# A change to a kernel

A Trainium2 kernel in raw Bass. Each change is traced through the code before it is run; then its result is given, and at the end why.

## The inputs

From the reference program:

~~~python
kernel_name = 'mk_conv_seq_d2_conv_nchw96_r2_b770cd'
~~~

The reference program's inputs, by name, type and shape:

~~~text
x: float32 [4, 48, 128, 128]
L0_conv_norm1_g: float32 [48]
L0_conv_norm1_b: float32 [48]
L0_conv_qkv_w: float32 [144, 48]
L0_conv_qkv_b: float32 [144]
L0_conv_rpb_table: float32 [225, 4]
L0_conv_proj_w: float32 [48, 48]
L0_conv_proj_b: float32 [48]
L0_conv_norm2_g: float32 [48]
L0_conv_norm2_b: float32 [48]
L0_conv_fc1_w: float32 [192, 48]
L0_conv_fc1_b: float32 [192]
L0_conv_fc2_w: float32 [48, 192]
L0_conv_fc2_b: float32 [48]
L0_conv_rel_idx: int32 [64, 64]
L1_conv_w1: float32 [288, 48]
L1_conv_g1: float32 [288]
L1_conv_b1: float32 [288]
L1_conv_m1: float32 [288]
L1_conv_v1: float32 [288]
L1_conv_wd: float32 [288, 1, 3, 3]
L1_conv_gd: float32 [288]
L1_conv_bd: float32 [288]
L1_conv_md: float32 [288]
L1_conv_vd: float32 [288]
L1_conv_w2: float32 [48, 288]
L1_conv_g2: float32 [48]
L1_conv_b2: float32 [48]
L1_conv_m2: float32 [48]
L1_conv_v2: float32 [48]
~~~

## The kernel

This version passes the check below. Parts that the changes do not touch are left out, as marked.

~~~python
from contextlib import ExitStack
import numpy as np
import concourse.bass as bass
from concourse import mybir
F32 = mybir.dt.float32
I32 = mybir.dt.int32
ALU = mybir.AluOpType
ACT = mybir.ActivationFunctionType
AX_X = mybir.AxisListType.X
P = 128
B, C, H, W = 4, 48, 128, 128
WS, NH = 8, 4
HD = C // NH
NT = WS * WS
EPS = 1e-5
ONE = 64
GW = 64
PAIRS = GW // (2 * WS)
TOK = PAIRS * 2 * NT
GROUPS = B * (H // WS) * (W // GW)
VB = 2 * 2 * HD
NB = 96
MID = 112
HID0 = 4 * C
HID1 = 288
PH, PW = 8, 8
PIN, POUT = (PH + 2) * (PW + 2), PH * PW
PC, PR = 8, 16
PATCHES = PC * PR
MROWS = 112
HALF = PC * PW
SC = HALF + 2
CH = 96
CHUNKS = HID1 // CH
TCH = 32
LOADS = CH // TCH
TAPROW = 32
HALVES = B * 2
STRIPS = GROUPS // 2
EXPANDS = PATCHES // 4
DEPTHS = CH // 4
# ... lines 42 to 49 left out
def prepare_tables(nc, d, block, scratch, psum, kb, kb_set):
    ctx = ExitStack()
    sb = lambda n, s, t=F32: ctx.enter_context(nc.sbuf_tensor(n, s, t))
    sem = lambda n: ctx.enter_context(nc.semaphore(n))
    ids = sb("ids", [P, NT * NT], I32)
    table, number = sb("table", [P, 2, NH]), sb("number", [P, 2])
# ... lines 56 to 58 left out
    eps = sb("eps_d", [P, 1])
# ... lines 60 to 68 left out
        sem(n) for n in ("hot", "looked_up", "b_copied", "b_stored", "kb_loaded"))
# ... lines 70 to 78 left out
    def _(pool):
# ... lines 80 to 84 left out
    def _(sp):
        for dst, src in ((ids[:, :], d["rel_idx"].partition_broadcast(P)), (number[:, :], d["number"])):
# ... lines 87 to 90 left out
        for t, rows in ((0, slice(0, P)), (1, slice(P, d["table"].shape[0]))):
# ... lines 92 to 99 left out
        for s in range(2):
            for h in range(NH):
                src = d["rel_bias"][h].rearrange("(n m) -> n m", m=NT)
# ... lines 103 to 115 left out
    def _(dve):
# ... lines 117 to 144 left out
    def _(act):
# ... lines 146 to 160 left out
    def _(pe):
        pe.wait_ge(table_loaded, 32)
        pe.wait_ge(hot, 2)
        for j in range(BLOCKS):
            for t in range(2):
                mm = nc.tensor.matmul(psum[0:NH, j, :], table[:, t, :], onehot[:, t, 512 * j:512 * j + 512],
# ... lines 167 to 171 left out
        for u in range(CHUNKS * NU):
# ... lines 173 to 175 left out
            for k in range(UNIT):
                mm = nc.tensor.matmul(psum[0:MROWS, u % 8, CH * k:CH * k + CH], places[:, j + k, 0:MROWS],
                                      taps[:, CH * c:CH * c + CH], start=True, stop=True)
            mm.then_inc(mat_ready, 1)
        pe.wait_ge(copied_a, NU // 2 * CHUNKS)
        pe.wait_ge(copied_v, NU // 2 * CHUNKS)
    return ctx, kb_loaded, mats_stored
def attention(nc, d):
    with ExitStack() as ctx:
        sb = lambda n, s, t=F32: ctx.enter_context(nc.sbuf_tensor(n, s, t))
        sem = lambda n: ctx.enter_context(nc.semaphore(n))
        ident = sb("ident", [P, P])
        headmask = sb("headmask", [P, NH])
        eps = sb("eps", [P, 1])
# ... lines 190 to 214 left out
        psum = ctx.enter_context(nc.psum_tensor("psum1", [P, 8, 512], F32))
# ... lines 216 to 222 left out
        w_loaded, fixed, w_bias, w_ready = sem("w_loaded"), sem("fixed"), sem("w_bias"), sem("w_ready")
        ident_put, lnrow_put = sem("ident_put"), sem("lnrow_put")
        x_loaded = [sem(f"x_loaded{s}") for s in range(2)]
        stored = [sem(f"mid_stored{s}") for s in range(2)]
        x_turned, x_copied, sum_done, cen_done, sq_done, var_done, ln_done, rstd_done, xn_done = (
            sem(n) for n in ("x_turned", "x_copied", "sum_done", "cen_done", "sq_done", "var_done", "ln_done",
                             "rstd_done", "xn_done"))
        xnT_ready, xnT_copied, qk_ready, q_copied, kb_done = (
            sem(n) for n in ("xnT_ready", "xnT_copied", "qk_ready", "q_copied", "kb_done"))
        v_ready, v_copied, s_ready, top_done, sub_done, exp_done = (
            sem(n) for n in ("v_ready", "v_copied", "s_ready", "top_done", "sub_done", "exp_done"))
        pT_ready, pT_copied, o_ready, den_done, rden_done, prob_done, oT_copied, y_ready, res_done = (
            sem(n) for n in ("pT_ready", "pT_copied", "o_ready", "den_done", "rden_done", "prob_done", "oT_copied",
                             "y_ready", "res_done"))
        sum2_done, cen2_done, sq2_done, var2_done, ln2_done, rstd2_done, mid_done = (
            sem(n) for n in ("sum2_done", "cen2_done", "sq2_done", "var2_done", "ln2_done", "rstd2_done", "mid_done"))
        HALF_G = PAIRS * NH // 2
        W_LOADS = 9
        W_FIXED, FIXED = 3, 18
        def has(g):
            return not isinstance(g, int) or 0 <= g < GROUPS
        def schedule(eng, step):
            for i in range(-4, 6):
                step(i, i % 2)
            with eng.Fori(6, GROUPS - 7, 2) as i:
                step(i, 0)
                step(i + 1, 1)
            for i in range(GROUPS - 6, GROUPS + 4):
                step(i, i % 2)
        block = ctx.enter_context(nc.Block(name="attention"))
        @block.gpsimd
        def _(pool):
            constants = [(t[...], 0.0) for t in (w_qk, w_v, w_o)]
# ... lines 256 to 263 left out
        def _(act):
            act.wait_ge(fixed, W_FIXED)
            for dst, src in ((ident[:, :], d["ident"]), (headmask[:, :], d["headmask"]), (qkv_w[:, :], d["qkv_wT"]),
# ... lines 267 to 269 left out
                act.dma_start(dst, src).then_inc(w_loaded, 16)
# ... lines 271 to 273 left out
        def _(dve):
# ... lines 275 to 277 left out
            for s in range(2):
                last = nc.vector.tensor_copy(qa[s][0:NT, :].rearrange("q (n t) -> q n t", n=2 * PAIRS),
                                             bc(ident[0:NT, 0:NT], 1, 2 * PAIRS))
            last.then_inc(ident_put, 1)
            nc.vector.tensor_scalar(w_qk[0:C, 0:C], qkv_w[:, 0:C], ln_g[:, 0:1], HD ** -0.5, ALU.mult, ALU.mult)\
                .then_inc(w_ready, 1)
            nc.vector.tensor_scalar(w_qk[0:C, ONE:ONE + C], qkv_w[:, C:2 * C], ln_g[:, 0:1], None, ALU.mult)\
                .then_inc(w_ready, 1)
            nc.vector.tensor_scalar(w_v[0:C, 0:C], qkv_w[:, 2 * C:3 * C], ln_g[:, 0:1], None, ALU.mult)\
                .then_inc(w_ready, 1)
            dve.wait_ge(w_bias, 1)
            nc.vector.tensor_tensor(lnrow[:, :], ps_x[0:1, 0:3 * C], qkv_b[:, :], ALU.add).then_inc(lnrow_put, 1)
            dve.wait_ge(lnrow_put, 1)
            one = slice(ONE, ONE + 1)
            nc.vector.tensor_scalar(w_qk[one, 0:C], lnrow[:, 0:C], HD ** -0.5, None, ALU.mult).then_inc(w_ready, 1)
            nc.vector.tensor_copy(w_qk[one, ONE:ONE + C], lnrow[:, C:2 * C]).then_inc(w_ready, 1)
            nc.vector.tensor_copy(w_v[one, 0:C], lnrow[:, 2 * C:3 * C]).then_inc(w_ready, 1)
        @block.tensor
        def _(pe):
# ... lines 297 to 301 left out
        def _(sp):
# ... lines 303 to 315 left out
        def _(pe):
            pe.wait_ge(w_ready, 6)
            pe.wait_ge(ident_put, 1)
            pe.wait_ge(fixed, FIXED)
            pe.wait_ge(kb_loaded, 16 * 2 * NH)
            def step(i, s):
                if isinstance(i, int):
                    for sem, g in ((v_copied, i), (x_copied, i + 3), (res_done, i - 3), (oT_copied, i - 2)):
                        if has(g):
                            pe.wait_ge(sem, g + 1)
                if has(i):
# ... lines 327 to 329 left out
                    for n in range(2 * PAIRS):
                        p, w = divmod(n, 2)
                        mm = nc.tensor.matmul(ps_s[NT * w:NT * w + NT, p // 2, 256 * (p % 2):256 * (p % 2) + 256],
                                              qa[s][:, NT * n:NT * n + NT], kb[s][:, n, :, :], start=True, stop=True)
                    mm.then_inc(s_ready, 1)
# ... lines 335 to 341 left out
                if has(i + 2):
                    for p in range(PAIRS):
                        mm = nc.tensor.transpose(ps_t[0:C, P * p:P * p + P], xn[s][:, p, :], ident[:, :])
                    mm.then_inc(xnT_ready, 1)
# ... lines 346 to 349 left out
                if has(i - 1):
                    wait(pe, pT_copied, 2 * i - 2)
                    for p in range(PAIRS):
                        if p % (PAIRS // 2) == 0:
                            pe.wait_ge(prob_done, 2 * i - 1 + p // (PAIRS // 2))
                        for h in range(2):
                            src = prob[1 - s][:, NH * p + 2 * h:NH * p + 2 * h + 2, :]
                            at = 256 * (p % 2) + P * h
                            mm = nc.tensor.transpose(ps_p[:, p // 2, at:at + P], src, ident[:, :])
                        if p % (PAIRS // 2) == 1:
                            mm.then_inc(pT_ready, 1)
                if has(i + 4):
                    for p in range(PAIRS):
                        mm = nc.tensor.transpose(ps_x[:, C * p:C * p + C], xs[s][:, P * p:P * p + P], ident[0:C, 0:C])
                    mm.then_inc(x_turned, 1)
                if has(i - 2):
                    pe.wait_ge(oT_copied, i - 1)
                    wait(pe, res_done, i - 2)
                    for p in range(PAIRS):
                        mm = nc.tensor.matmul(ps_y[:, C * p:C * p + NB], oT[:, P * p:P * p + P], w_o[:, :],
                                              start=True, stop=True)
                    mm.then_inc(y_ready, 1)
                if has(i - 1):
                    pe.wait_ge(pT_copied, 2 * i)
                    for p in range(PAIRS):
                        for w in range(2):
                            for h in range(2):
                                at = VB * (2 * p + h) + 2 * HD * w
                                tok = P * p + NT * w
                                mm = nc.tensor.matmul(ps_o[32 * h:32 * h + 2 * HD, tok:tok + NT], vb[1 - s][:, at:at + 2 * HD],
                                                      probT[:, p, h, NT * w:NT * w + NT], start=True, stop=True)
                    mm.then_inc(o_ready, 1)
                if has(i + 1):
                    if has(i + 4):
                        pe.wait_ge(x_copied, i + 5)
                    for p in range(PAIRS):
                        mm = nc.tensor.matmul(ps_x[:, C * p:C * p + NB], xnT[1 - s][:, P * p:P * p + P], w_v[:, :],
                                              start=True, stop=True)
                    mm.then_inc(v_ready, 1)
            schedule(pe, step)
        @block.vector
        def _(dve):
            def step(i, s):
                def total(k):
                    r = slice(HALF_G * k, HALF_G * (k + 1))
                    nc.vector.tensor_reduce(den[1 - s][:, r], prob[1 - s][:, r, :], AX_X, ALU.add).then_inc(den_done, 1)
# ... lines 396 to 412 left out
                if has(i - 3):
                    dve.wait_ge(res_done, i - 2)
                    nc.vector.tensor_reduce(sums2[1 - s][:, :], m, AX_X, ALU.add).then_inc(sum2_done, 1)
                if has(i - 1):
                    inverse(1)
                if has(i + 3):
                    dve.wait_ge(x_copied, i + 4)
                    x = xtok[:, bass.ds(i + 3, 1), :, :].rearrange("q g p c -> q (g p) c")
                    nc.vector.tensor_reduce(sums[1 - s][:, :], x, AX_X, ALU.add).then_inc(sum_done, 1)
                if has(i - 3):
                    dve.wait_ge(sum2_done, i - 2)
                    nc.vector.scalar_tensor_tensor(cen2[1 - s][:, :, :], bc(sums2[1 - s][:, :], 2, C), -1.0 / C, m,
                                                   ALU.mult, ALU.add).then_inc(cen2_done, 1)
# ... lines 426 to 429 left out
                if has(i + 3):
                    dve.wait_ge(sum_done, i + 4)
                    x = xtok[:, bass.ds(i + 3, 1), :, :].rearrange("q g p c -> q (g p) c")
                    nc.vector.scalar_tensor_tensor(cen[1 - s][:, :, :], bc(sums[1 - s][:, :], 2, C), -1.0 / C, x,
                                                   ALU.mult, ALU.add).then_inc(cen_done, 1)
# ... lines 435 to 438 left out
                if has(i + 1):
                    dve.wait_ge(qk_ready, i + 2)
                    nc.vector.tensor_copy(qa[1 - s][ONE:ONE + C, :], ps_k[0:C, :]).then_inc(q_copied, 1)
                if has(i + 3):
                    dve.wait_ge(sq_done, i + 4)
                    nc.vector.tensor_reduce(sq_sums[1 - s][:, :], sq[:, :, :], AX_X, ALU.add).then_inc(var_done, 1)
                if has(i - 3):
                    dve.wait_ge(sq2_done, i - 2)
                    nc.vector.tensor_reduce(sq_sums2[1 - s][:, :], sq2[:, :, :], AX_X, ALU.add).then_inc(var2_done, 1)
            schedule(dve, step)
        @block.scalar
        def _(act):
            nc.scalar.preload_act_table_set("natural_log_exp_and_others")
            def keys(i, s, heads):
                for h in heads:
                    last = nc.scalar.activation(
# ... lines 455 to 457 left out
            def step(i, s):
# ... lines 459 to 465 left out
                if has(i):
                    act.wait_ge(v_ready, i + 1)
                    for h in range(2):
                        for w in range(2):
                            dst = vb[s][NT * h:NT * h + NT, :].rearrange(
                                "q (b w h e) -> q b w h e", w=2, h=2, e=HD)[:, :, w, h, :]
                            src = ps_x[NT * w:NT * w + NT, 0:PAIRS * C].rearrange("q (b h e) -> q b h e", h=2, e=HD)
                            last = nc.scalar.activation(dst, src[:, :, h, :], ACT.Copy)
                    last.then_inc(v_copied, 1)
# ... lines 475 to 488 left out
                if has(i + 4):
                    if isinstance(i, int) and i == 5:
                        act.wait_ge(mats_stored[0], 16 * LOADS * 2)
                        act.wait_ge(mats_stored[1], 16 * LOADS)
# ... lines 493 to 508 left out
        def _(pool):
            def step(i, s):
                if has(i - 1):
                    for k in range(2):
                        r = slice(HALF_G * k, HALF_G * (k + 1))
                        pool.wait_ge(rden_done, 2 * i - 1 + k)
                        nc.gpsimd.tensor_tensor(prob[1 - s][:, r, :], prob[1 - s][:, r, :], bc(rden[1 - s][:, r], 2, NT),
                                                ALU.mult).then_inc(prob_done, 1)
                if has(i - 4):
                    pool.wait_ge(rstd2_done, i - 3)
                    nc.gpsimd.tensor_tensor(mid[s][:, :, 0:C], cen2[s][:, :, :], bc(rstd2[s][:, :], 2, C),
                                            ALU.mult).then_inc(mid_done, 1)
# ... lines 521 to 524 left out
                if has(i + 3):
                    pool.wait_ge(cen_done, i + 4)
                    nc.gpsimd.tensor_tensor(sq[:, :, :], cen[1 - s][:, :, :], cen[1 - s][:, :, :], ALU.mult).then_inc(sq_done, 1)
# ... lines 528 to 531 left out
def mlp(nc, d, block, room, psum, stored, emptied):
    REST = HID0 - P
    with ExitStack() as ctx:
        used = [0]
        def sb(name, shape):
            size = int(np.prod(shape[1:]))
            at, used[0] = used[0], used[0] + size
            t = room[0:shape[0], at:at + size]
            if len(shape) == 2:
                return t
            axes = "abc"[:len(shape) - 1]
            return t.rearrange(f"q ({' '.join(axes)}) -> q {' '.join(axes)}", **dict(zip(axes, shape[1:])))
        sem = lambda n: ctx.enter_context(nc.semaphore(n))
        ident = sb("ident2", [P, P])
        fc1, bias_row = sb("fc1", [C, HID0]), sb("bias_row", [1, HID0])
        g, b = sb("g2", [C, 1]), sb("b2", [C, 1])
        w1 = sb("w1", [P, HID0])
        w2 = sb("w2", [P, NT])
# ... lines 550 to 557 left out
        assert used[0] <= PATCHES * CH
        ps_t, ps_h, ps_y = psum[:, 0:2, :], psum[:, 2:5, :], psum[:, 5:7, :]
        fixed, w_loaded, w_bias, w_ready = sem("m_fixed"), sem("m_loaded"), sem("m_bias"), sem("m_ready")
        loaded = [sem(f"mid_loaded{s}") for s in range(2)]
        gelu_done, y_done = emptied
        turned, ln_copied, x_copied, hid_ready, y_ready = (
            sem(n) for n in ("m_turned", "m_ln_copied", "m_x_copied", "m_hid_ready", "m_y_ready"))
        def has(j):
            return not isinstance(j, int) or 0 <= j < STRIPS
        def schedule(eng, step):
            for j in range(-1, 4):
                step(j, j % 2)
            with eng.Fori(4, STRIPS - 5, 2) as j:
                step(j, 0)
                step(j + 1, 1)
            for j in range(STRIPS - 4, STRIPS + 1):
                step(j, j % 2)
        @block.sync
        def _(sp):
# ... lines 577 to 580 left out
            for dst, src in ((ident[:, :], d["ident"]), (fc1[:, :], d["fc1_wT"]), (g[:, :], d["n2_g"]), (b[:, :], d["n2_b"]),
                             (w2[:, 0:C], d["fc2_wT"][0:P, :]), (w2r[0][0:REST, 0:C], d["fc2_wT"][P:HID0, :]),
                             (w2r[1][REST:P, 0:C], d["fc2_wT"][P:HID0, :]), (b1[:, :], d["fc1_b"][0:P, :]),
                             (b1r[0:REST, :], d["fc1_b"][P:HID0, :]), (b1r[REST:P, :], d["fc1_b"][P:HID0, :]),
                             (b2c[0:C, :], d["fc2_b"]), (b2c[ONE:ONE + C, :], d["fc2_b"])):
                sp.dma_start(dst, src).then_inc(w_loaded, 16)
# ... lines 587 to 599 left out
            schedule(sp, step)
        @block.tensor
        def _(pe):
            pe.wait_ge(w_loaded, 16 * 12)
            nc.tensor.matmul(ps_y[0:1, 0, 0:HID0], b[:, :], fc1[:, :], start=True, stop=True).then_inc(w_bias, 1)
            pe.wait_ge(w_ready, 3)
            def step(j, s):
                if has(j + 1):
# ... lines 608 to 610 left out
                    for k in range(2):
                        for p in range(PAIRS):
                            mm = nc.tensor.transpose(ps_t[0:MID, k, P * p:P * p + P], mid[1 - s][:, k, p, :], ident[:, :])
                    mm.then_inc(turned, 1)
                if has(j - 1):
                    pe.wait_ge(gelu_done, 3 * j)
                    wait(pe, y_done, j - 2)
                    for half in range(2):
                        for k in range(2):
                            mm = nc.tensor.matmul(ps_y[64 * k:64 * k + 64, 1 - s, :], w2r[k][:, :] if half else w2[:, :],
                                                  hid[1 - s][:, 2 if half else k, :], start=(half == 0), stop=(half == 1))
                    mm.then_inc(y_ready, 1)
                if has(j):
                    pe.wait_ge(ln_copied, j + 1)
                    for k in range(2):
                        wait(pe, gelu_done, 3 * j - 2 + k)
                        nc.tensor.matmul(ps_h[:, k, :], w1[:, 0:P], lnT[s][:, k, :], start=True, stop=True)\
                            .then_inc(hid_ready, 1)
                    wait(pe, gelu_done, 3 * j)
                    for k in range(2):
                        mm = nc.tensor.matmul(ps_h[REST * k:REST * k + REST, 2, :], w1[:, P:HID0], lnT[s][:, k, :],
                                              start=True, stop=True)
                    mm.then_inc(hid_ready, 1)
            schedule(pe, step)
        @block.vector
        def _(dve):
            for t in (w1, w2, w2r[0], w2r[1]):
                nc.vector.memset(t[...], 0.0)
            nc.vector.memset(b2c[:, :], 0.0).then_inc(fixed, 1)
            for t in (lnT[0], lnT[1], xT[0], xT[1], y[0], y[1]):
                last = nc.vector.memset(t[...], 0.0)
            last.then_inc(w_ready, 1)
            dve.wait_ge(w_ready, 1)
            for s in range(2):
                nc.vector.memset(lnT[s][ONE:ONE + 1, :, :], 1.0)
            dve.wait_ge(w_loaded, 16 * 12)
            dve.wait_ge(w_bias, 1)
            nc.vector.tensor_copy(bias_row[:, :], ps_y[0:1, 0, 0:HID0]).then_inc(w_ready, 1)
            nc.vector.tensor_scalar(w1[0:C, :], fc1[:, :], g[:, 0:1], None, ALU.mult)
            dve.wait_ge(w_ready, 2)
            nc.vector.tensor_copy(w1[ONE:ONE + 1, :], bias_row[:, :]).then_inc(w_ready, 1)
            def step(j, s):
                if has(j - 1):
# ... lines 654 to 657 left out
                    nc.vector.tensor_tensor(y[1 - s][:, :, 1:GW + 1].rearrange("q r (n c) -> q n r c", c=WS),
                                            px(ps_y[:, 1 - s, :]), px(xT[1 - s][:, :]), ALU.add).then_inc(y_done, 1)
                if has(j + 1):
                    wait(dve, y_done, j)
                    dve.wait_ge(turned, j + 2)
                    for k in range(2):
                        r = slice(64 * k, 64 * k + C)
                        last = nc.vector.tensor_scalar(xT[1 - s][r, :], ps_t[ONE:ONE + C, k, :], b2c[r, 0:1], None, ALU.add)
                    last.then_inc(x_copied, 1)
            schedule(dve, step)
        @block.scalar
        def _(act):
            act.wait_ge(w_ready, 3)
            def step(j, s):
                if has(j + 1):
                    act.wait_ge(turned, j + 2)
                    nc.scalar.activation(lnT[1 - s][0:C, :, :].rearrange("q k t -> q (k t)"),
                                         ps_t[0:C, :, :].rearrange("q k t -> q (k t)"), ACT.Copy).then_inc(ln_copied, 1)
                if has(j):
                    for k in range(3):
                        act.wait_ge(hid_ready, 3 * j + k + 1)
                        nc.scalar.activation(hid[s][:, k, :], ps_h[:, k, :], ACT.Gelu,
                                             bias=(b1r if k == 2 else b1)[:, 0:1]).then_inc(gelu_done, 1)
            schedule(act, step)
def conv(nc, d):
    with ExitStack() as ctx:
        sb = lambda n, s: ctx.enter_context(nc.sbuf_tensor(n, s, F32))
        sem = lambda n: ctx.enter_context(nc.semaphore(n))
        ident = sb("ident3", [P, P])
        eps = sb("eps3", [P, 1])
        w1 = sb("ew", [P, CHUNKS, CH])
        w2 = sb("pw", [P, CHUNKS, NT])
        q = {n: sb(f"q_{n}", [CH, C]) for n in "gvt"}
        c2 = {n: sb(f"c_{n}", [P, 1]) for n in "gbmvt"}
        SLOTS = 5
        SIDE = HALF // 2 + 2
# ... lines 694 to 703 stand in the diff
        h2T = [sb(f"h2T{s}", [P, 2, PART * POUT]) for s in range(2)]
        y = sb("yc", [P, PR * PH, PC // 2 * PW])
        psum = ctx.enter_context(nc.psum_tensor("psum2", [P, 8, 512], F32))
        ring = [psum[:, s, :] for s in range(4)]
        ps_t = [psum[:, 4 + k, :] for k in range(2)]
# ... lines 709 to 714 stand in the diff
        y_ready, y_done, y_stored = sem("c_y_ready"), sem("c_y_done"), sem("c_y_stored")
        img_stored = [sem(f"img_stored{s}") for s in range(2)]
        mlp_gelu, mlp_done = sem("gelu_done"), sem("m_y_done")
        STEPS = [(pc, a, PART) for pc in range(PC // 2) for a in range(0, PR, PART)]
        NSTEP = len(STEPS)
        def schedule(eng, first, chunk):
            first()
            with eng.Fori(0, HALVES // 2 - 1, 1) as b:
                for hx in range(2):
                    for c in range(CHUNKS):
                        chunk(b, hx, c, False)
# ... lines 726 to 735 stand in the diff
            return slot_of[:j].count(slot_of[j])
        def place_of(j):
            s = slot_of[j]
            before = [i for i in range(j) if slot_of[i] == s]
            return s, before[-1] + 1 if before else max(i for i in range(PR) if slot_of[i] == s) + 1 - PR
        def number(b, hx, c):
            return 2 * CHUNKS * b + CHUNKS * hx + c
        def before_expand(k):
            return (EXPANDS + DEPTHS) // 2 * k
        def before_depthwise(k):
            return (EXPANDS + DEPTHS) // 2 * k + EXPANDS // 2
        def evacuate(activation, j, expand):
            bank = ring[j % 4]
            if expand:
                p0 = PATCHES // 2 * (j % 2) + 4 * (j // 2)
                dst = h1[0:PIN, :, p0:p0 + 4].rearrange("q c p -> q p c")
                src = bank[0:PIN, 0:4 * CH].rearrange("q (p c) -> q p c", c=CH)
            else:
                dst = h2[:, :, 4 * j:4 * j + 4].rearrange("q p c -> q c p")
                src = bank[POUT * (j % 2):POUT * (j % 2) + POUT, 0:4 * PATCHES].rearrange("q (c p) -> q c p", c=4)
            if activation:
# ... lines 757 to 791 stand in the diff
                nc.gpsimd.memset(t, value).then_inc(fixed, 1)
                pool.wait_ge(fixed, n + 1)
            loads = [(ident[:, :], d["ident"]), (w1[0:C, :, :], d["w1T"]), (w1[ONE:ONE + C, :, :], d["w1T"])]
            loads += [(e[n], d[f"bn1_{n}"].partition_broadcast(P)) for n in "gbmv"]
            loads += [(w2[0:CH, k, 0:C], d["w2T"][CH * k:CH * k + CH, :]) for k in range(CHUNKS)]
            loads += [(q[n][:, :], d[f"bn2_{n}"].partition_broadcast(CH)) for n in "gv"]
            loads += [(c2[n][r:r + C, :], d[f"bn2_{n}"].rearrange("(c a) -> c a", a=1)) for n in "gbmv" for r in (0, ONE)]
            assert len(loads) == 20
            for dst, src in loads:
                pool.dma_start(dst, src).then_inc(w_loaded, 16)
            nc.gpsimd.memset(y[:, :, :], 0.0).then_inc(y_stored, 32)
            pool.wait_ge(y_stored, 32)
            for s in range(2):
                pool.wait_ge(img_stored[s], 32 * (H // WS // 2))
            for j in range(PR):
                slot, nth = place_of(j)
                wait(pool, cut, nth)
                lo, hi, off = piece_rows(j)
                for r in range(2):
# ... lines 811 to 818 stand in the diff
            sp.wait_ge(fixed, FIXED)
            for s in range(LOADS):
                sp.dma_start(mats[s][0:MROWS, :, :], d["conv_mats"][s]).then_inc(mats_loaded[s], 16)
            for s in range(2):
                sp.wait_ge(img_stored[s], 32 * (STRIPS // 2))
            def load_half(b, hx, h):
                for j in range(PR):
                    slot, nth = place_of(j)
                    wait(sp, cut, PR * h + nth)
                    lo, hi, off = piece_rows(j)
                    for r in range(2):
                        x0 = HALF * hx + HALF // 2 * r
                        sp.dma_start(piece[slot][ONE * r:ONE * r + C, off:off + hi - lo, :],
                                     d["img_images"][:, b, lo:hi, x0:x0 + SIDE]).then_inc(piece_loaded[slot], 16)
            def chunk(b, hx, c, last):
                k = number(b, hx, c)
                if not last:
                    for s in range(LOADS):
# ... lines 837 to 843 stand in the diff
                    for r in range(2):
                        sp.dma_start(d["out"][4 * b + 2 * hx + r], y[64 * r:64 * r + C, 0:H, :].rearrange("c y x -> c (y x)"))\
                            .then_inc(y_stored, 16)
            schedule(sp, lambda: None, chunk)
            sp.wait_ge(y_stored, 32 * HALVES + 32)
        @block.tensor
        def _(pe):
            pe.wait_ge(w_ready, 5)
            def bank_free(before, j):
                wait(pe, unit_dve if j % 2 else unit_act, before + (j - 4) // 2 + 1)
# ... lines 854 to 870 stand in the diff
                        pe.wait_ge(mats_loaded[j // (DEPTHS // LOADS)], 16 * (k + 1))
                    for u in range(2):
                        bank_free(before_depthwise(k), j + u)
                    for n in range(4):
                        for u in range(2):
                            ch = 4 * (j + u) + n
                            mm = nc.tensor.matmul(ring[(j + u) % 4][POUT * u:POUT * u + POUT, PATCHES * n:PATCHES * (n + 1)],
                                                  mats[ch // TCH][:, ch % TCH, :], h1[:, ch, :], start=True, stop=True)
                            if n == 3:
                                mm.then_inc(unit_ready, 1)
            def first():
# ... lines 882 to 899 stand in the diff
                            for p in range(m):
                                patch = PR * (pc + PC // 2 * r) + a + p
                                at = POUT * (m * r + p)
                                mm = nc.tensor.transpose(ps_t[n % 2][0:CH, at:at + POUT], h2[:, patch, :],
                                                         ident[0:POUT, 0:POUT])
                        mm.then_inc(turned, 1)
                    if n >= 1:
                        m = STEPS[n - 1][2]
                        pe.wait_ge(copied, NSTEP * k + n)
                        if n >= 3:
                            pe.wait_ge(y_done, NSTEP * k + n - 2)
                        for r in range(2):
                            mm = nc.tensor.matmul(ps_y[(n - 1) % 2][64 * r:64 * r + 64, 0:POUT * m], w2[:, c, :],
                                                  h2T[(n - 1) % 2][:, r, :], start=True, stop=True)
                        mm.then_inc(y_ready, 1)
            schedule(pe, first, chunk)
        @block.scalar
        def _(act):
            act.wait_ge(w_loaded, 16 * 20)
# ... lines 919 to 940 stand in the diff
        @block.vector
        def _(dve):
            dve.wait_ge(root, 3)
            for t, v in ((e, 1), (q, 1), (c2, 1)):
                last = nc.vector.reciprocal(t["v"][...], t["t"][...])
            last.then_inc(w_ready, 1)
            dve.wait_ge(w_ready, 1)
            for t in (e, q, c2):
                last = nc.vector.tensor_tensor(t["t"][...], t["v"][...], t["g"][...], ALU.mult)
            last.then_inc(w_ready, 1)
            dve.wait_ge(w_ready, 2)
            for t in (e, c2):
                nc.vector.tensor_tensor(t["m"][...], t["m"][...], t["t"][...], ALU.mult)
            nc.vector.tensor_tensor(w1[:, :, :], w1[:, :, :], e["t"], ALU.mult)
            nc.vector.tensor_tensor(w2[0:CH, :, 0:C], w2[0:CH, :, 0:C], bc(q["t"][:, :], 1, CHUNKS), ALU.mult)\
                .then_inc(w_ready, 1)
            dve.wait_ge(w_ready, 3)
            for t in (e, c2):
                last = nc.vector.tensor_tensor(t["b"][...], t["b"][...], t["m"][...], ALU.subtract)
            last.then_inc(w_ready, 1)
            dve.wait_ge(w_ready, 4)
# ... lines 962 to 978 stand in the diff
                rows = slice(PH * a, PH * (a + m))
                cols = slice(PW * pc, PW * pc + PW)
                dst = y[:, rows, cols]
                src = ps_y[n % 2][:, 0:POUT * m].rearrange("q (r x) -> q r x", x=PW)
                if c == 0:
                    if n == 0:
                        dve.wait_ge(y_stored, 32 * (2 * b + hx) + 32)
# ... lines 986 to 992 stand in the diff
                    last.then_inc(y_done, 1)
                elif c == CHUNKS - 1:
                    nc.vector.scalar_tensor_tensor(dst, src, c2["b"][:, 0:1], dst, ALU.add, ALU.add).then_inc(y_done, 1)
                else:
# ... lines 997 to 1018 stand in the diff
    d["tok_mid"] = d["tok_mid"].rearrange("g q (p e) -> g q p e", e=MID)
    d["img_strips"] = d["img_mid"].rearrange("c (j r) x -> c j r x", r=WS)
    d["img_images"] = d["img_mid"].rearrange("c (b y) x -> c b y x", b=B)
    attention(nc, d)
    conv(nc, d)
def tap_places():
    places = np.zeros((TAPROW + 1, POUT, P), np.float32)
    for r in range(PH):
        for c in range(PW):
            for t in range(9):
                places[t, r * PW + c, (r + t // 3) * (PW + 2) + c + t % 3] = 1
    places[TAPROW, :, PIN] = 1
    return places
def head_mask():
    mask = np.zeros((P, NH), np.float32)
    for h in range(NH):
        mask[ONE + HD * h:ONE + HD * (h + 1), h] = 1
    return mask
def kernel(**inputs):
    from concourse.bacc import Bacc
    from concourse.bass_utils import run_bass_kernel_spmd
    L0 = lambda n: np.asarray(inputs["L0_conv_" + n])
    L1 = lambda n: np.asarray(inputs["L1_conv_" + n])
    x = np.asarray(inputs["x"])
    groups = x.reshape(B, C, H // WS, WS, W // GW, GW // WS, WS).transpose(0, 2, 4, 1, 5, 3, 6)
    arrays = {
        "x_groups": groups.reshape(GROUPS, C, TOK),
        "n1_g": L0("norm1_g").reshape(C, 1), "n1_b": L0("norm1_b").reshape(C, 1),
        "qkv_wT": L0("qkv_w").T, "qkv_b": L0("qkv_b").reshape(1, 3 * C),
        "table": L0("rpb_table"), "rel_idx": L0("rel_idx").reshape(NT * NT),
        "proj_wT": L0("proj_w").T, "proj_b": L0("proj_b").reshape(1, C),
        "n2_g": L0("norm2_g").reshape(C, 1), "n2_b": L0("norm2_b").reshape(C, 1),
        "fc1_wT": L0("fc1_w").T, "fc1_b": L0("fc1_b").reshape(HID0, 1),
        "fc2_wT": L0("fc2_w").T, "fc2_b": L0("fc2_b").reshape(C, 1),
        "w1T": L1("w1").T, "wd": L1("wd").reshape(HID1, 9).T, "w2T": L1("w2").T,
        "ident": np.eye(P, dtype=np.float32), "headmask": head_mask(), "places": tap_places(),
        "number": np.arange(2 * P, dtype=np.float32).reshape(2, P).T,
    }
    for k, bn in (("1", "bn1"), ("2", "bn2")):
        for n in "gbmv":
            arrays[f"{bn}_{n}"] = L1(n + k)
# ... lines 1060 to 1064 left out
    halves = (B, W // HALF, 2, C, H, HALF // 2)
    for n, shape in (("conv_mats", (HID1 // TCH, MROWS, TCH, POUT)), ("rel_bias", (NH, NT * NT)),
                     ("tok_mid", (GROUPS, P, PAIRS * MID)), ("img_mid", (C, B * H, W + 2))):
        d[n] = nc.dram_tensor(n, shape, F32, kind="Internal").ap()
    d["out"] = nc.dram_tensor("out", (B * 4, C, H * HALF // 2), F32, kind="ExternalOutput").ap()
    block_program(nc, d)
    got = run_bass_kernel_spmd(nc, [arrays], core_ids=[0]).results[0]["out"]
    return got.reshape(halves).transpose(0, 3, 4, 1, 2, 5).reshape(B, C, H, W)
~~~

## The check

Each version is built for the chip and then run in the instruction-level simulator with its race detector on. The run must end, and the outputs must be finite and agree with the reference within bounds. A version can fail by a data race, a semaphore race, a deadlock, NaN or inf, wrong values, a read of memory that it has not written, or a refusal by the build. The simulator fills memory that was never written with NaN and refuses most reads of bytes that still belong to an earlier tile.

## Change 1, to the kernel above

~~~diff
--- before.py
+++ after.py
@@ -694,10 +694,9 @@
         BIAS = (C, ONE + C)
         PART = 4
         piece = [sb(f"piece{s}", [P, PH + 2, SIDE]) for s in range(SLOTS)]
-        xp = sb("xp", [P, PATCHES // 2, PIN])
+        xp = [sb(f"xp{s}", [P, PATCHES // 2, PIN]) for s in range(2)]
         h1 = sb("h1", [P, CH, PATCHES])
-        et = sb("expand_bn", [P, 5, CHUNKS, CH])
-        e = {n: et[:, j] for j, n in enumerate("gbmvt")}
+        e = {n: h1[:, CHUNKS * j:CHUNKS * (j + 1), 0:CH] for j, n in enumerate("gbmvt")}
         room = sb("room", [P, PATCHES * CH])
         h2 = room[0:POUT, :].rearrange("q (p c) -> q p c", c=CH)
         mats = [sb(f"mats{s}", [P, TCH, POUT]) for s in range(LOADS)]
@@ -709,6 +708,7 @@
         ps_y = [psum[:, 6 + s, :] for s in range(2)]
         fixed, w_loaded, root, w_ready = sem("c_fixed"), sem("c_loaded"), sem("c_root"), sem("c_ready")
         piece_loaded, first_loaded, cut, border_set = [sem(f"piece_loaded{s}") for s in range(SLOTS)], sem("first_loaded"), sem("cut"), sem("border_set")
+        ones_row = sem("ones_row")
         mats_loaded = [sem(f"mats_loaded{s}") for s in range(LOADS)]
         unit_ready, unit_act, unit_dve = sem("unit_ready"), sem("unit_act"), sem("unit_dve")
         turned, copied = sem("c_turned"), sem("c_copied")
@@ -726,10 +726,14 @@
             for hx in range(2):
                 for c in range(CHUNKS):
                     chunk(HALVES // 2 - 1, hx, c, hx == 1 and c == CHUNKS - 1)
-        CUT = CHUNKS - 2
+        LEAD = 2
+        assert EXPANDS == 2 * NSTEP
+        def units_at(n):
+            at = 2 * (n + LEAD - 1)
+            return range(0, 2 * LEAD, 2) if n == 0 else range(at, min(at + 2, EXPANDS), 2)
         def more(b, hx):
             return not (hx == 1 and isinstance(b, int))
-        FIXED = 2 + 5 + 2 + SLOTS + 1 + LOADS + 2 + 2 * SLOTS
+        FIXED = 2 + 5 + 2 + SLOTS + 2 + LOADS + 1 + 2 * SLOTS
         slot_of = [0] + [1 + j % (SLOTS - 2) for j in range(1, PR - 1)] + [SLOTS - 1]
         PER_HALF = [slot_of.count(s) for s in range(SLOTS)]
         def nth_in_slot(j):
@@ -757,35 +761,35 @@
                 return nc.scalar.activation(dst, src, ACT.Relu)
             return nc.vector.tensor_scalar(dst, src, 0.0, None, ALU.max)
         block = ctx.enter_context(nc.Block(name="mlp_conv"))
-        def cut_piece(copy, j):
+        def cut_piece(hx, j):
             slot, _ = place_of(j)
             src = piece[slot][:, :, :]
             src = bass.AP(src.tensor, src.offset, [list(src.ap[0]), [PW, PC // 2], [SIDE, PH + 2], [1, PW + 2]])
-            dst = xp[:, :, :].rearrange("k (c j) (r x) -> k j c r x", j=PR, x=PW + 2)[:, j]
-            copy(dst, src).then_inc(cut, 1)
-        def close_borders(eng, memset, hx, h):
+            dst = xp[hx][:, :, :].rearrange("k (c j) (r x) -> k j c r x", j=PR, x=PW + 2)[:, j]
+            nc.gpsimd.tensor_copy(dst, src).then_inc(cut, 1)
+        def close_borders(pool, hx, h):
             def ones(r):
                 at = ONE * r + 32
-                return xp[at:at + 32, :, :].rearrange("k (c j) (r x) -> k c j r x", j=PR, x=PW + 2)
-            eng.wait_ge(cut, PR * (h + 1))
+                return xp[hx][at:at + 32, :, :].rearrange("k (c j) (r x) -> k c j r x", j=PR, x=PW + 2)
+            pool.wait_ge(cut, PR * (h + 1))
             if hx == 0:
-                last = memset(ones(0)[:, 0, :, :, 0], 0.0)
+                last = nc.gpsimd.memset(ones(0)[:, 0, :, :, 0], 0.0)
             else:
-                last = memset(ones(1)[:, PC // 2 - 1, :, :, PW + 1], 0.0)
+                last = nc.gpsimd.memset(ones(1)[:, PC // 2 - 1, :, :, PW + 1], 0.0)
             last.then_inc(border_set, 1)
-            eng.wait_ge(border_set, 2 * h + 1)
+            pool.wait_ge(border_set, 2 * h + 1)
             for r in range(2):
-                memset(ones(r)[:, :, 0, 0, :], 0.0)
-                last = memset(ones(r)[:, :, PR - 1, H - PH * (PR - 1) + 1:, :], 0.0)
+                nc.gpsimd.memset(ones(r)[:, :, 0, 0, :], 0.0)
+                last = nc.gpsimd.memset(ones(r)[:, :, PR - 1, H - PH * (PR - 1) + 1:, :], 0.0)
             last.then_inc(border_set, 1)
         def piece_rows(j):
             lo, hi = max(PH * j - 1, 0), min(PH * j + PH + 1, H)
             return lo, hi, lo - (PH * j - 1)
         @block.gpsimd
         def _(pool):
-            constants = [(t[...], 0.0) for t in (w1, w2, *c2.values(), *h2T, *piece, xp)]
+            constants = [(t[...], 0.0) for t in (w1, w2, *c2.values(), *h2T, *piece, *xp)]
             constants += [(t[96:P, :, :], 0.0) for t in mats]
-            constants += [(h1[96:P, :, :], 1.0), (eps[:, :], EPS)]
+            constants += [(eps[:, :], EPS)]
             constants += [(t[at:at + 32, :, :], 1.0) for t in piece for at in (32, ONE + 32)]
             assert len(constants) == FIXED
             for n, (t, value) in enumerate(constants):
@@ -811,8 +815,20 @@
                     pool.dma_start(piece[slot][ONE * r:ONE * r + C, off:off + hi - lo, :],
                                    d["img_images"][:, 0, lo:hi, HALF // 2 * r:HALF // 2 * r + SIDE]).then_inc(first_loaded, 16)
                 pool.wait_ge(first_loaded, 32 * (j + 1))
-                cut_piece(nc.gpsimd.tensor_copy, j)
-            close_borders(pool, nc.gpsimd.memset, 0, 0)
+                cut_piece(0, j)
+            close_borders(pool, 0, 0)
+            pool.wait_ge(w_ready, 5)
+            nc.gpsimd.memset(h1[96:P, :, :], 1.0).then_inc(ones_row, 1)
+            def chunk(b, hx, c, last):
+                if c == 0 and more(b, hx):
+                    h = 2 * b + hx + 1
+                    pool.wait_ge(unit_ready, 2 * before_depthwise(number(b, hx, c)))
+                    for j in range(PR):
+                        slot, _ = place_of(j)
+                        pool.wait_ge(piece_loaded[slot], 32 * (PER_HALF[slot] * (h - 1) + nth_in_slot(j) + 1))
+                        cut_piece(1 - hx, j)
+                    close_borders(pool, 1 - hx, h)
+            schedule(pool, lambda: None, chunk)
         mlp(nc, d, block, room, psum, img_stored, (mlp_gelu, mlp_done))
         @block.sync
         def _(sp):
@@ -837,7 +853,7 @@
                         sp.wait_ge(unit_ready, 2 * before_depthwise(k) + DEPTHS // LOADS * (s + 1))
                         sp.dma_start(mats[s][0:MROWS, :, :], d["conv_mats"][LOADS * ((c + 1) % CHUNKS) + s])\
                             .then_inc(mats_loaded[s], 16)
-                if c == CUT and more(b, hx):
+                if c == 0 and more(b, hx):
                     load_half(b + hx, 1 - hx, 2 * b + hx + 1)
                 if c == CHUNKS - 1:
                     sp.wait_ge(y_done, NSTEP * (k + 1))
@@ -854,17 +870,16 @@
             def emptied(before):
                 pe.wait_ge(unit_act, before)
                 pe.wait_ge(unit_dve, before)
-            def expand(k, c):
-                for j in range(0, EXPANDS, 2):
+            def expand(k, c, hx, j):
+                for u in range(2):
+                    bank_free(before_expand(k), j + u)
+                for p in range(4):
                     for u in range(2):
-                        bank_free(before_expand(k), j + u)
-                    for p in range(4):
-                        for u in range(2):
-                            rows = slice(ONE * u, ONE * u + ONE)
-                            mm = nc.tensor.matmul(ring[(j + u) % 4][0:PIN, CH * p:CH * p + CH], xp[rows, 2 * j + p, :],
-                                                  w1[rows, c, :], start=True, stop=True)
-                            if p == 3:
-                                mm.then_inc(unit_ready, 1)
+                        rows = slice(ONE * u, ONE * u + ONE)
+                        mm = nc.tensor.matmul(ring[(j + u) % 4][0:PIN, CH * p:CH * p + CH], xp[hx][rows, 2 * j + p, :],
+                                              w1[rows, c, :], start=True, stop=True)
+                        if p == 3:
+                            mm.then_inc(unit_ready, 1)
             def depthwise(k):
                 for j in range(0, DEPTHS, 2):
                     if j % (DEPTHS // LOADS) == 0:
@@ -882,18 +897,21 @@
                 pe.wait_ge(mlp_gelu, 3 * STRIPS)
                 pe.wait_ge(mlp_done, STRIPS)
                 pe.wait_ge(border_set, 2)
-                expand(0, 0)
+                for j in range(0, EXPANDS, 2):
+                    expand(0, 0, 0, j)
+                pe.wait_ge(ones_row, 1)
             def chunk(b, hx, c, last):
                 k = number(b, hx, c)
                 emptied(before_depthwise(k))
                 depthwise(k)
-                if not last:
-                    if c == CHUNKS - 1:
-                        pe.wait_ge(border_set, 2 * (2 * b + hx + 2))
-                    expand(k + 1, (c + 1) % CHUNKS)
-                if last:
-                    emptied(before_expand(k + 1))
+                if not last and c == CHUNKS - 1:
+                    pe.wait_ge(border_set, 2 * (2 * b + hx + 2))
                 for n in range(NSTEP + 1):
+                    if not last:
+                        for j in units_at(n):
+                            expand(k + 1, (c + 1) % CHUNKS, (hx + 1) % 2 if c == CHUNKS - 1 else hx, j)
+                    if n == 0:
+                        emptied(before_expand(k + 1))
                     if n < NSTEP:
                         pc, a, m = STEPS[n]
                         for r in range(2):
@@ -919,22 +937,21 @@
             nc.scalar.activation(e["t"], e["v"], ACT.Sqrt, bias=eps[:, :]).then_inc(root, 1)
             nc.scalar.activation(q["t"][:, :], q["v"][:, :], ACT.Sqrt, bias=eps[0:CH, :]).then_inc(root, 1)
             nc.scalar.activation(c2["t"][:, :], c2["v"][:, :], ACT.Sqrt, bias=eps[:, :]).then_inc(root, 1)
-            def units(before, expand):
-                for j in range(0, EXPANDS if expand else DEPTHS, 2):
+            def units(before, expand, which):
+                for j in which:
                     act.wait_ge(unit_ready, 2 * before + j + 1)
                     evacuate(True, j, expand).then_inc(unit_act, 1)
             def chunk(b, hx, c, last):
                 k = number(b, hx, c)
-                units(before_depthwise(k), False)
-                if not last:
-                    units(before_expand(k + 1), True)
+                units(before_depthwise(k), False, range(0, DEPTHS, 2))
                 for n in range(NSTEP):
-                    m = STEPS[n][2]
+                    if not last:
+                        units(before_expand(k + 1), True, units_at(n))
                     act.wait_ge(turned, NSTEP * k + n + 1)
                     nc.scalar.activation(h2T[n % 2][0:CH, :, :].rearrange("q r t -> q (r t)"), ps_t[n % 2][0:CH, :],
                                          ACT.Copy).then_inc(copied, 1)
             def first():
-                units(0, True)
+                units(0, True, range(0, EXPANDS, 2))
                 for s in range(2):
                     act.wait_ge(img_stored[s], 32 * (STRIPS // 2))
             schedule(act, first, chunk)
@@ -962,17 +979,12 @@
             for at, row in zip((32, ONE + 32), BIAS):
                 lanes = slice(at, at + 32)
                 last = nc.vector.scalar_tensor_tensor(
-                    w1[lanes, :, :].rearrange("q k c -> q (k c)"), e["b"][lanes, :, :].rearrange("q k c -> q (k c)"),
-                    ident[lanes, row:row + 1], w1[lanes, :, :].rearrange("q k c -> q (k c)"), ALU.mult, ALU.add)
+                    w1[lanes, :, :], e["b"][lanes, :, :], ident[lanes, row:row + 1], w1[lanes, :, :], ALU.mult, ALU.add)
             last.then_inc(w_ready, 1)
-            def next_piece(j, h):
-                slot, _ = place_of(j)
-                dve.wait_ge(piece_loaded[slot], 32 * (PER_HALF[slot] * (h - 1) + nth_in_slot(j) + 1))
-                cut_piece(nc.vector.tensor_copy, j)
-            def units(before, expand):
-                for j in range(1, EXPANDS if expand else DEPTHS, 2):
-                    dve.wait_ge(unit_ready, 2 * before + j + 1)
-                    evacuate(False, j, expand).then_inc(unit_dve, 1)
+            def units(before, expand, which):
+                for j in which:
+                    dve.wait_ge(unit_ready, 2 * before + j + 2)
+                    evacuate(False, j + 1, expand).then_inc(unit_dve, 1)
             def add(n, b, hx, c, k):
                 pc, a, m = STEPS[n]
                 dve.wait_ge(y_ready, NSTEP * k + n + 1)
@@ -986,7 +998,7 @@
                     for r in range(2):
                         t = slice(64 * r, 64 * r + C)
                         p0 = PR * pc + a
-                        x = xp[t, p0:p0 + m, :].rearrange("k j (r x) -> k j r x", x=PW + 2)[:, :, 1:PH + 1, 1:PW + 1]
+                        x = xp[hx][t, p0:p0 + m, :].rearrange("k j (r x) -> k j r x", x=PW + 2)[:, :, 1:PH + 1, 1:PW + 1]
                         last = nc.vector.tensor_tensor(
                             y[t, rows, cols].rearrange("q (j r) x -> q j r x", j=m),
                             ps_y[n % 2][t, 0:POUT * m].rearrange("q (j r x) -> q j r x", j=m, x=PW), x, ALU.add)
@@ -997,22 +1009,16 @@
                     nc.vector.tensor_tensor(dst, src, dst, ALU.add).then_inc(y_done, 1)
             def chunk(b, hx, c, last):
                 k = number(b, hx, c)
-                units(before_depthwise(k), False)
-                if not last:
-                    units(before_expand(k + 1), True)
-                cutting = c == CUT and more(b, hx)
+                units(before_depthwise(k), False, range(0, DEPTHS, 2))
                 for n in range(NSTEP + 1):
+                    if not last:
+                        units(before_expand(k + 1), True, units_at(n))
                     if n >= 1:
                         add(n - 1, b, hx, c, k)
-                    if cutting and n < PR:
-                        next_piece(n, 2 * b + hx + 1)
-                if cutting:
-                    close_borders(dve, nc.vector.memset, 1 - hx, 2 * b + hx + 1)
             def first():
-                units(0, True)
+                units(0, True, range(0, EXPANDS, 2))
                 for s in range(2):
                     dve.wait_ge(img_stored[s], 32 * (STRIPS // 2))
-            assert NSTEP >= PR
             schedule(dve, first, chunk)
 def block_program(nc, d):
     d["mid_strips"] = d["tok_mid"].rearrange("(j k) q e -> j q k e", k=2)
~~~

### Trace

1. Hunks in order.
 - Buffers: `xp` becomes two tensors `xp0`, `xp1`. `et` goes, and `e` becomes views `h1[:, 3j:3j+3, 0:96]`.
 - Semaphores: `ones_row` is new.
 - Schedule: `CUT` goes, `LEAD` and `units_at` arrive, and `FIXED` is recounted.
 - Piece cutting: `cut_piece` and `close_borders` take `hx` and run on gpsimd only.
 - Constants: `*xp` is listed, and the `h1[96:P]` memset leaves the list.
 - Pool: it gains the late `h1[96:P]` memset and a `chunk` loop cutting the next half.
 - SP: `load_half` moves from c = 1 to c = 0.
 - PE: `expand` handles one unit pair, `first` waits `ones_row`, and `chunk` interleaves expands with transposes.
 - ACT and DVE: `units` takes a range, and expand units are interleaved with `copied` or `add`.
 - DVE: the w1 bias op takes 3-D operands, the residual reads `xp[hx]`, and cutting is removed.

2. Space, in bytes per partition.
 - Small tensors: ident 512, eps 4, w1 1152, w2 768, q 576, c2 20; together 3032.
 - Pieces 5 x 1360 = 6800; xp 2 x 25600 = 51200; h1 49152; room 49152; mats 24576; h2T 4096; y 16384.
 - The sum is 204392. The Trainium skill's SBUF page gives about 208 KiB usable, 212992. The margin is about 8.4 KiB, so the tensors fit.

3. Constants count. w1, w2 (2), c2 (5), h2T (2), piece (5), xp (2), mats (3), eps (1) and the ones lanes (10) make 30. `FIXED = 2 + 5 + 2 + SLOTS + 2 + LOADS + 1 + 2 * SLOTS` is also 30, so the assert holds.

4. The `e` views. Are they written before they are read?
 - g, b, m and v are filled by `loads` through `(e[n], d[f"bn1_{n}"].partition_broadcast(P))` with the old shape [P, 3, 96], now with row step 128.
 - ACT waits `w_loaded, 16 * 20` and writes `e["t"]`. DVE starts after `root, 3`.
 - The views take h1 channel rows 0 to 14 of 96, which do not overlap each other.
 - The 3-D operands of the bias op match in shape, and each starts at lane 32 or 96, so its SBUF inputs share a quadrant.
 - mlp works in `room`, not h1. The reads are covered.

5. When is `h1` first overwritten?
 - The last reader of `e` is the bias op, whose `last.then_inc(w_ready, 1)` is the fifth increment. The first of its two instructions precedes it in the same DVE queue.
 - PE opens with `pe.wait_ge(w_ready, 5)`, so no expand, and hence no evacuation, precedes the end of those reads.
 - The pool memset also follows `pool.wait_ge(w_ready, 5)`. Scratch use against overwrite closes on both sides.

6. The moved memset against the evacuations: do the partitions overlap?
 - The memset is `nc.gpsimd.memset(h1[96:P, :, :], 1.0)`, partitions 96 to 127, all 96 x 128 elements.
 - The evacuation is `dst = h1[0:PIN, :, p0:p0 + 4]`. `PIN = (PH + 2) * (PW + 2)` = 100, so it writes partitions 0 to 99.
 - They share partitions 96, 97, 98 and 99 at every column. In the old version the memset sat among the constants, ahead of `fixed`, `w_loaded` and `w_ready`, so those four rows were always overwritten later by real values, with 1.0 remaining from row 100 up.

7. Does any wait put the memset before the first evacuation?
 - Pool order: the cuts of half 0, `close_borders(pool, 0, 0)` raising `border_set` to 2, `wait_ge(w_ready, 5)`, then the memset raising `ones_row` to 1.
 - PE order in `first`: `mlp_gelu`, `mlp_done`, `border_set` at 2, then `for j in range(0, EXPANDS, 2): expand(0, 0, 0, j)`, and only after that loop `pe.wait_ge(ones_row, 1)`.
 - ACT in `first`: `units(0, True, range(0, EXPANDS, 2))` waits `unit_ready` at 1, 3, ... and writes h1 at once. DVE does the same with values j + 2.
 - For j = 0, PE raises `unit_ready` once `border_set` is 2, with `ones_row` still possibly 0. ACT then writes h1[0:100, :, 0:4] with no wait on `ones_row`, and DVE writes columns 64 to 67.
 - Could the opposite order be enforced, the memset after all evacuations? The pool waits on neither `unit_act` nor `unit_dve` before it. Neither direction is ordered.

8. Is the overlap real in time, or masked by an earlier event?
 - `border_set` reaches 2 only after the pool's image loads, which wait `img_stored`, so after the mlp strips are stored. `w_ready` has no dependence on mlp output in the printed lines and can be 5 well before.
 - The last border memset thus releases PE and, on the same queue, is followed by the h1 memset: 12288 elements per partition, about 10 us even at one element per cycle at 1.2 GHz.
 - ACT and DVE begin evacuating about a matmul batch later, within that span.
 - The wait on `ones_row` protects only the depthwise reads of row 100. The four image rows have two unordered writers, and a late memset would also leave 1.0 there.

9. The remaining places, briefly.
 - `units_at`: n = 0 gives 0, 2; n = 1 gives 4; n = 14 gives 30; n = 15 and 16 are empty. All 16 pairs are covered.
 - `emptied(before_expand(k + 1))` asks for 28(k + 1) per engine, which is expand 16 plus depthwise 12 per chunk. At n = 0 it comes after expands 0 and 2, but needs only depthwise evacuations, which both engines do before any expand unit.
 - Ring reuse: at n = 1, j = 4 asks for `before + 1`, and ACT and DVE do units 0 and 2 at their n = 0, before the waits on `turned` or `y_ready`. No cycle appears.
 - `xp[1 - hx]` rewriting waits `unit_ready` past the expand of the current chunk. PE issues that expand after the previous half's last expand, and its later banks depend on DVE evacuations queued after the old residual adds. Ordered.
 - SP loads pieces at c = 0 after `cut` waits satisfied by the pool's earlier cuts, and the pool's `piece_loaded` counts are those DVE used before.

10. Weighing. Space, shapes, scratch reads and the interleaved schedule hold. The fault met first is in the prologue: gpsimd's memset of `h1[96:P]` and the ACT/DVE evacuations into `h1[0:100]` write partitions 96 to 99 with nothing between them. It stands on every schedule as an unordered pair, so a race detector should report it before wrong values could be compared. The forecast is a data race.

Verdict before the run: it fails with a data race (chance of passing: 4 in 100).

### Result

The version failed with a data race.

~~~text
RaceCondition: Single-core race (core 0)
WRITE(h1) without proper synchronization with prior op WRITE(h1) which is Pool instruction #900, but this WRITE is only synchronized with Pool instructions through #899.
Prior Instruction I-2930 :  PL Memset wait:S[c_ready]>=5 out=[dt.float32@h1_set+1179648:[[12288, 32], [1, 12288]]] mode=Const constant=1065353216  update:S[ones_row]++1
Current Instruction I-10788 : ACT Activation wait:S[unit_ready]>=1 out=[dt.float32@h1_set:[[12288, 100], [1, 4], [128, 96]]] in=[dt.float32@psum2_set:[[4096, 100], [1, 384]], 0, 1, 0] func=ActivationFunctionType.Relu  update:S[unit_act]++1
~~~

## Trying a fix

Step 7 found it: I-2930 is its late gpsimd memset of `h1[96:P]`, and I-10788 is ACT's first evacuation, 100 partitions after `unit_ready` 1. PE must wait for `ones_row` before its first expand, which orders ACT and DVE together.

~~~diff
--- before.py
+++ after.py
@@ -898,7 +898,7 @@
                 pe.wait_ge(mlp_done, STRIPS)
                 pe.wait_ge(border_set, 2)
+                pe.wait_ge(ones_row, 1)
                 for j in range(0, EXPANDS, 2):
                     expand(0, 0, 0, j)
-                pe.wait_ge(ones_row, 1)
             def chunk(b, hx, c, last):
                 k = number(b, hx, c)
~~~

Every `unit_ready` increment now follows PE's wait on `ones_row`, so both evacuating engines write after the memset, and rows 96 to 99 keep image values. The memset needs only `w_ready` at 5, which no expand feeds, so no cycle arises. Counts and space stay as they were. The remaining risk is a later fault in the pool's new `chunk` loop or the interleaving, which the first run never reached; their waits recount cleanly. Chance of passing: 88 in 100.

The patched version passed the check.

The patched version passed, so the run confirms the order memset, `ones_row`, first expand, evacuations; it was not run on a chip. The patch cures the fault and gives up only the overlap of the memset with the first expands. The forecast's "The memset needs only `w_ready` at 5" is false: on Pool it also follows the `img_stored` waits, the cuts and `close_borders(pool, 0, 0)`. No other printed place needs the same mend.

## Why change 1 failed

The deciding rule, that two engines writing the same bytes need a semaphore between them, is in the Trainium skill's architecture page and in the message. In the earlier kernel the memset was one of the constants: `pool.wait_ge(fixed, n + 1)` put it before the loads and so before `w_ready` 5, which PE awaits. A chip is exposed too: a late memset would leave 1.0 over image rows 96 to 99 (not run).

The trace in hindsight. The forecast was right. Step 8 misread the timing, which does not change the verdict. Pool's `img_stored` waits ask for `32 * (H // WS // 2)`, 256 of the 1024 per semaphore that all 64 strips give, so `border_set` can reach 2 while the mlp still runs and not only after its strips are stored. The conv sections of ACT and DVE that lead to `w_ready` 5 stand after the `mlp` call, so in those engines' streams they follow the mlp work. PE and the memset are therefore more likely released together by `w_ready` 5 than by the last border memset; the overlap in time remains. Step 8 is also too narrow on what `ones_row` protects: the depthwise matmul reads `h1[:, ch, :]`, all 128 partitions, so the wait covers the reads of rows 100 to 127 and not of row 100 only. Steps 6 and 7 decided the case.

The recounts agree: 204392 bytes, 30 constants, 16 expand pairs, 28 evacuations per engine and chunk.

The failing version was built and run, which bears out that the tensors fit and the assert holds (steps 2 and 3); beyond that its result settles steps 6 and 7. Step 9's closings on `xp`, the ring and the interleaving rest on lines that the patched version keeps unchanged, and its pass bears them out in the simulator. The deciding steps 6 and 7 rest on no left-out lines but the helper `wait`, which `bank_free` calls; step 9's ring reuse goes through it too, and its definition is left out.

To carry over. When a constant fill is moved out of the setup phase because its buffer now serves as scratch, compare its partition range with every later writer. Where they overlap and the writer's values must stay, check that the fill is ordered before the first overlapping writer and not only before the first reader.
